# Two-stage transformer with spectral gating, attention and expert selection over batches

A Trainium2 kernel in raw Bass, and a series of changes to it. Each change is traced through the code, then its result is given.

The kernel runs two software-pipelined attention stages, `one` and `two`, over 16 batches. Each stage has an order string, and every engine walks the same list and runs its own part of each entry, with `OFF_1` and `OFF_2` shifting an entry to another batch. PSUM banks are handed round by `Ring` objects, in which `full` counts the tensor engine's fills and `free` counts the reads of each emptying engine. All ordering between engines is by semaphores, and each `Signal` in `primed` gets one starting increment so that the first pass can wait on a batch that does not exist. Weights and constants are loaded and memset at the start and are guarded by `loads`, `loads_first`, `setup_pool` and `setup_dve`.

## The inputs

The reference program's inputs, by name, type and shape:

~~~text
x: float32 [16, 1, 224, 224]
txt: float32 [16, 128, 192]
L0_tok_W: float32 [192, 256]
L0_attn_W_A: float32 [192, 12]
L0_attn_W_V: float32 [192, 192]
L0_attn_W_proj: float32 [192, 192]
L0_attn_b_proj: float32 [192]
L0_ffn_in_weight: float32 [768, 192]
L0_ffn_in_bias: float32 [768]
L0_ffn_out_weight: float32 [768, 192]
L1_attn_sc_token: float32 [1, 196, 192]
L1_attn_W_qkv: float32 [192, 576]
L1_attn_W_proj: float32 [192, 192]
L1_attn_b_proj: float32 [192]
L1_ffn_w_router: float32 [4, 192]
L1_ffn_gamma1: float32 [192]
L1_ffn_beta1: float32 [192]
L1_ffn_w1: float32 [1344, 192]
L1_ffn_b1: float32 [1344]
L1_ffn_w2: float32 [384, 960]
L1_ffn_b2: float32 [384]
~~~

## The kernel

This version passes the check below. Parts that the changes do not touch are left out, as marked.

~~~python
import numpy as np
import concourse.bass as bass
from concourse import mybir
from contextlib import ExitStack
B = 16
IMG, TXT, SC = 196, 128, 196
N = IMG + TXT
C = 192
P, T = 108, 3
KC = 96
KP = 128
H, D = 12, 16
NK1 = N + SC
TK1, KT1 = P, 5
LAST1 = NK1 - (KT1 - 1) * TK1
TK2, KT2 = P, T
FH = 768
FT = FH // 128
E, CAP = 4, N // 2
SCK = (128, C - 128)
PAD = 8 * ((CAP + 7) // 8) - CAP
ROUNDS = (CAP + PAD) // 8
NF = N // 2 + 1
FW = 82
SCALE = float(D) ** -0.5
Q_PARTS = (0, 0, 0, 1, 1, 2)
K_PARTS = (0, 1, 2, 0, 1, 0)
GROUPS = 3
NP = 12
EPS4, EPS5 = 1e-5, 1e-6
ORDER_1 = (
    "a ln2_1 m m m s v_0.0 s ln2_3 s s v_0.1 m s m p v_1.0 s recip s",
    "t2_0 m a s t2_1 m m s",
    "m s a s hid0 m hid1 pack2",
    "m hid2 shared hid3 s m s hid4 m m p norm a m",
    "hid5 m s s m proj4_0.0 m den proj4_0.1 s spread0 spread1 proj4_1 s s ln4_0 a s ln4_1 r ln4_2 hx s",
    "out_0.0 m m out_0.1 a m p out_0.2 ln4_3 out_0.3 m out_1.0 m out_1.1",
    "s m s ln3_0 tok.0 s tok.1 m m s hab t4_0 t4_1 ln3_1 s m a m log m s t5_0",
    "exp p m s s ln3_3 t5_1 s m s a",
    "s prob m t3_0 hc m s t3_1 a ln1_0 m qk0 m m qk1 s s qk2 s s ln1_1 p r",
    "s todram s prt a s s",
    "a s t1_0 t1_1 s s ln1_3 zv s",
    "val_0.0 zs val_0.1 s val_1 pack0 zt s m m m dft_0.0 m p pack1 m a m s m dft_0.1 m s m dft_1.0 m m",
    "m dft_1.1 s of s a s",
    "s m s m m a s inv_0.0 s m p s m s m s",
    "inv_0.1 inv_1.0 inv_1.1 s r proj_0.0 proj_0.1 proj_1 xload s ln2_0 a",
)
OFF_1 = {"den": -1, "recip": -1, "spread": -1, "norm": -1, "proj4": -1, "ln4": -1, "hx": -1, "t4": -1, "t5": -1,
         "log": -1, "exp": -1, "prob": -1, "prt": -1, "v": 0, "pack2": 0, "hab": 0,
         "t2": 1, "hid": 1, "out": 1, "hc": 1, "ln3": 1, "t3": 1, "qk": 1, "todram": 1, "pack0": 1, "pack1": 1,
         "tok": 2, "ln1": 2, "t1": 2, "zv": 2, "val": 2, "zs": 2, "zt": 2, "dft": 2, "of": 2, "inv": 2,
         "proj": 2, "ln2_0": 2, "ln2": 1, "xload": 3}
ORDER_2 = (
    "a m m m v_0.0 s m p den m s m pack2 v_0.1 m m s scale0 v_1.0 m scale1",
    "p spread0 s m s m m s s qk0 s spread1 s recip qk1 p r a s s todram qk2",
    "a s",
    "m m m s p s m out_0.0 yload s m m m s a s s norm m m p m out_0.1",
    "out_0.2 m s m out_0.3 s s pack0 a",
    "r p out_1.0 s out_1.1 s s a",
    "fin_0.0 s s m a s s p m",
    "fin_0.1 s s a m s s m fin_1.0 s m s p m m s hold end hid0 hid1 pack1 m m m s tload hid2 p m m",
    "a hid3 r hid4 hid5",
)
OFF_2 = {"den": -1, "recip": -1, "spread": -1, "norm": -1, "fin": -1, "end": -1, "v": 0, "out": 0, "pack2": 0,
         "tload": 0, "hold": -1, "yload": 2, "scale": 1, "qk": 1, "hid": 1, "todram": 1, "pack0": 1, "pack1": 1}
BY_DVE = ("zt", "inv", "proj", "out", "proj4", "log", "prt", "fin", "qk")
BY_ACT = ("tok", "t1", "zv", "val", "dft", "t2", "hid", "t3", "v", "t4", "t5")
def has(i, lo, hi):
    return not isinstance(i, int) or lo <= i <= hi
def stem(name):
    return name.rstrip("0123456789").rstrip("_") if name[:2] != "ln" else name[:3]
def number(name):
    tail = name[len(name.rstrip("0123456789")):]
    return int(tail) if tail else 0
def base(step):
    return step if step in BY_DVE + BY_ACT else stem(step)
class Signal:
    def __init__(self, sem, per, primed=1, first=0):
        self.sem, self.per, self.primed, self.first, self.passed = sem, per, primed, first, 0
    def at(self, i, n):
        return (i + self.primed) * self.per + n
class Ring:
    def __init__(self, name, banks, uses, signal, first):
        self.banks, self.nb, self.side, self.shared = banks, banks.shape[1], 0, ()
        self.start = {use: u for u, (use, _) in enumerate(uses)}
        self.uses = [who for _, who in uses]
        self.full = signal(name + "_full", len(uses), first=first)
        self.free = {e: signal(f"{name}_free_{e}", self.uses.count(e), first=first) for e in sorted(set(self.uses))}
    def passed(self, n):
        self.full.passed = n
        for e, s in self.free.items():
            s.passed = self.uses[:n].count(e)
# ... lines 93 to 103 left out
    def emptied_at(self, eng, i, u):
        s = self.free[self.uses[u]]
        eng.wait_ge(s.sem, s.at(i, self.uses[:u + 1].count(self.uses[u])))
    def filled(self, eng, i, use):
        eng.wait_ge(self.full.sem, self.full.at(i, self.start[use] + 1))
    def emptied(self, eng, i, use):
        self.emptied_at(eng, i, self.start[use])
    def bank(self, eng, i, use):
        u = self.start[use]
        if self.sharing(i):
            self.emptied_at(eng, i if u else i - 1, u - 1 if u else len(self.uses) - 1)
            return self.banks[:, self.side, :]
        if u >= self.nb:
            self.emptied_at(eng, i, u - self.nb)
        else:
            p = len(self.uses) - 1
            while p % self.nb != u % self.nb:
                p -= 1
            self.emptied_at(eng, i - 1, p)
        return self.banks[:, u % self.nb, :]
    def at(self, i, use):
        return self.banks[:, self.side if self.sharing(i) else self.start[use] % self.nb, :]
    def sharing(self, i):
        return isinstance(i, int) and i in self.shared
    def all_emptied(self, eng, i, n):
        for e, s in self.free.items():
            eng.wait_ge(s.sem, s.at(i, self.uses[:n].count(e)))
# ... lines 131 to 192 left out
    def live(self, item, i):
        kind, what, _ = item
        if kind == "p":
            return False
        if kind == "step":
            return what != "shared" and has(i + self.offsets[what if what in self.offsets else base(what)], 0, B - 1)
        return has({"s": i, "a": i - (what == GROUPS * self.kt - 1)}.get(kind, i + (what == 0 or kind == "m" and what[0] == 0)), 0, B - 1)
    def batch(self, i, q):
        return i if q else i + 1
def build(nc, A):
    fp32, bf16, i32 = mybir.dt.float32, mybir.dt.bfloat16, mybir.dt.int32
    ALU, ACT, AX = mybir.AluOpType, mybir.ActivationFunctionType, mybir.AxisListType
    ctx = ExitStack()
    with ctx:
        def sb(name, shape, dt=fp32):
            return ctx.enter_context(nc.sbuf_tensor(name, shape, dt))
        primed = []
        def signal(name, per=1, prime=1, first=0):
            s = Signal(ctx.enter_context(nc.semaphore(name)), per, prime - first, first)
            if per and prime:
                primed.append(s)
            return s
# ... lines 215 to 304 left out
        lin = ctx.enter_context(nc.psum_tensor("lin", [128, 2, 512], fp32))
        mps = ctx.enter_context(nc.psum_tensor("mps", [128, 3, 512], fp32))
        sps = ctx.enter_context(nc.psum_tensor("sps", [128, 2, 512], fp32))
        aps = ctx.enter_context(nc.psum_tensor("aps", [128, 512], fp32))
        def dram(name, shape, dt=fp32):
            return nc.dram_tensor(name, shape, dt, kind="Internal").ap()
# ... lines 311 to 323 left out
        PICKED = (range(B // 2 + 1, B - 1), range(1, 6))
# ... lines 325 to 358 left out
        def iteration(eng, who, i, att, quad, sums, maxima, rows, step):
            for n, entry in enumerate(att.items):
                first, last = (isinstance(i, int) and i == k for k in (att.first_pass, B))
                if not (first and n < att.begin or last and n >= att.end):
                    item(eng, who, i, att, quad, sums, maxima, rows, step, entry)
        def woven(i):
            def held(entry):
                kind, what, _ = entry
                if i == B - 1:
                    return kind == "m" and what[0] == 0 and ("r", 2, 0) not in passed
                return kind == "a" and what == two.kt - 1 and not any(x[1] == "proj4_1" for x in passed)
            passed, order = [], []
            rest = [(n, x) for n, x in enumerate(two.items) if i == B or n >= two.begin]
            for n, x in enumerate(one.items):
                if i == B and n >= one.end:
                    break
                passed.append(x)
                order.append((one, x))
                while rest and (0.1 + 0.9 * rest[0][0] / len(two.items)) * len(one.items) <= n and not held(rest[0][1]):
                    order.append((two, rest.pop(0)[1]))
            return order + [(two, x) for _, x in rest]
        def turn(eng, run_one, run_two, start=None):
            for i in (B - 1, B):
                if start:
                    start()
                for att, entry in woven(i):
                    if att is one:
                        run_one(i, entry)
                    else:
                        run_two(i - B, entry)
# ... lines 389 to 398 left out
        def second_loop(eng, run, after):
            for i in PICKED[1]:
                run(i)
                after.get(i, nothing)()
            with eng.Fori(PICKED[1][-1] + 1, B - 2) as i:
                run(i)
            for i in range(B - 2, B + 1):
                run(i)
        def nothing(*_):
            pass
        def comes_first(att, j):
            return att is two and isinstance(j, int) and j == 0
        loads_first, loads, setup_dve, setup_pe, setup_act, setup_pool, sc_first, sc_rest, sc_mid, sc_pieces, sc_scr, sc_pack = (
            signal(n, 0) for n in ("loads_first", "loads", "setup_dve", "setup_pe", "setup_act", "setup_pool", "sc_first",
                                   "sc_rest", "sc_mid", "sc_pieces", "sc_scr", "sc_pack"))
        x_in = signal("x_in", 48, prime=0)
        hab_ready = signal("hab_ready", 16)
        hc_ready = signal("hc_ready", 16)
        ln1_done = signal("ln1_done")
        ln2_done = signal("ln2_done")
        ln3_done = signal("ln3_done")
        ln4_done = signal("ln4_done", 2)
        spread_known = [signal(f"ln{n + 1}_spread") for n in range(4)]
# ... lines 422 to 438 left out
        tail_in = signal("tail_in", 32)
        yT_ready = signal("yT_ready", 2)
        fin_ready = signal("fin_ready")
        stored = signal("stored", 16)
        held = signal("held")
        dve_link = signal("dve_link", 0)
        gate_pe, gate_pool, gate_sp = signal("gate_pe", 0), signal("gate_pool", 0), signal("gate_sp", 0)
        MEMSETS_POOL, SETUP_POOL, SETUP_DVE = 13, 17, 9
        block = ctx.enter_context(nc.Block())
        FIRST = [(w_tok, A["w_tok"]), (ident, A["ident"]), (w_a, A["w_a"]), (w_v0, A["w_v0"]), (dft, A["dft"]),
                 (idft, A["idft"]), (w_p0, A["w_p0"])]
        LOADS = [
            (w_in, A["w_in"]), (b_in, A["b_in"]), (w_qkv, A["w_qkv"]), (w_out, A["w_out"]),
            (w_r, A["w_r"]), (gamma, A["gamma"]), (beta, A["beta"]), (w_p1, A["w_p1"]), (w_1, A["w_1"]),
            (cum, A["cum"]), (cum8, A["cum8"])]
        HALF = B * E // 2
        NFIRST, NLOAD = len(FIRST), len(LOADS) + 6
        w_2s = prob[:, 0:6, 0:C]
        w_2as = prob[:, 6:9, 0:C]
        def tiles2(bank):
            return bank.rearrange("p (t c) -> p t c", t=2)[:, :, 0:C]
        @block.sync
        def _(sp):
            for s in primed:
                sp.sem_inc(s.sem, s.at(s.first, 0) + s.passed)
            for dst, src in FIRST:
                sp.dma_start(dst.ap(), src).then_inc(loads_first.sem, 16)
            for dst, src in LOADS[:4]:
                sp.dma_start(dst.ap(), src).then_inc(loads.sem, 16)
            sp.dma_start(xS[0:KC, :, N:NK1], A["sc"]).then_inc(loads.sem, 16)
            for dst, src in LOADS[4:]:
                sp.dma_start(dst.ap(), src).then_inc(loads.sem, 16)
            sp.dma_start(w_2[:, :, :], A["w_2"][:, 0]).then_inc(loads.sem, 16)
            sp.dma_start(w_2s, A["w_2"][:, 1]).then_inc(loads.sem, 16)
            sp.dma_start(w_2a[:, :, :], A["w_2a"][0]).then_inc(loads.sem, 16)
            sp.dma_start(w_2as, A["w_2a"][1]).then_inc(loads.sem, 16)
            sp.dma_start(b_2[:, :, :], A["b_2"].partition_broadcast(P)).then_inc(loads.sem, 16)
            def shared_keys():
                sp.wait_ge(setup_pool.sem, MEMSETS_POOL)
                sp.wait_ge(sc_pieces.sem, 2)
                for m in range(2):
                    sp.dma_start(scr_k[:, 128 * m:128 * m + SCK[m], 0:SC].rearrange("s p n -> p s n"),
                                 piece[0:SCK[m], m, :, 0:SC]).then_inc(sc_scr.sem, 16)
                sp.wait_ge(sc_scr.sem, 32)
                for r, s in enumerate(K_PARTS):
                    sp.dma_start(kpack[r * D:(r + 1) * D, :, N:NK1],
                                 scr_k[s, :, 0:SC].rearrange("(d h) n -> d h n", d=D)).then_inc(sc_pack.sem, 16)
                sp.wait_ge(sc_pack.sem, 16 * 6)
            def to_dram(att, j):
                sp.wait_ge(att.pack_in[-1].sem, att.pack_in[-1].at(j - 1, 64))
                if comes_first(att, j):
                    sp.wait_ge(one.pack_in[-1].sem, one.pack_in[-1].at(B - 1, 64))
                for m, p1 in ((0, 128), (1, 64)):
                    sp.wait_ge(att.third.sem, att.third.at(j, m + 1))
                    for r, n in ((0, 3), (3, 2), (5, 1)):
                        sp.dma_start(scr_q[r:r + n, 128 * m:128 * m + p1, :].rearrange("s p n -> p s n"),
                                     piece[0:p1, m, Q_PARTS[r]:Q_PARTS[r] + 1, :].broadcast_to([p1, n, N])).then_inc(att.scr_in.sem, 16)
                for m, p0, c0, c1 in ((1, 64, 0, 64), (2, 0, 64, C)):
                    sp.wait_ge(att.third.sem, att.third.at(j, m + 1))
                    sp.dma_start(scr_k[:, c0:c1, :].rearrange("s p n -> p s n"),
                                 piece[p0:128, m, :, :]).then_inc(att.scr_in.sem, 16)
            def pack(att, j, q):
                sp.wait_ge(att.scr_in.sem, att.scr_in.at(j, 128))
                sp.sem_inc(gate_sp.sem)
                sp.wait_ge(att.exped.sem, att.exped.at(j - 1, 4 * att.kt * (q + 1)))
                if comes_first(att, j):
                    sp.wait_ge(one.exped.sem, one.exped.at(B - 1, 4 * KT1 * (q + 1)))
                sp.dma_start(qpack[0:6 * D, 4 * q:4 * q + 4, 0:N],
                             scr_q.rearrange("s (d h) n -> (s d) h n", d=D)[:, 4 * q:4 * q + 4, :]).then_inc(att.pack_in[q].sem, 16)
                for r, n in ((0, 3), (3, 2), (5, 1)):
                    sp.dma_start(kpack[r * D:(r + n) * D, 4 * q:4 * q + 4, 0:N],
                                 scr_k[0:n].rearrange("s (d h) n -> (s d) h n", d=D)[:, 4 * q:4 * q + 4, :]
                                 ).then_inc(att.pack_in[q].sem, 16)
            def denominators(att, name, k, j):
# ... lines 513 to 524 left out
                else:
# ... lines 526 to 529 left out
                    for hd in range(4):
                        n = 32 if hd == 0 and att is one else D
                        sp.dma_start(bc[32 * hd:32 * hd + n, :, :], rec_d[hd].partition_broadcast(n)).then_inc(att.bc_in.sem, 16)
            def first_step(name, k, c, what, j, i):
                if name == "shared":
# ... lines 535 to 541 left out
                elif name == "hc":
                    front.emptied(sp, i, "out_1")
                    sp.wait_ge(hab_ready.sem, hab_ready.at(j - 1, 16))
                    sp.dma_start(hc[:, :, :], h[:, :, :]).then_inc(hc_ready.sem, 16)
                elif name == "hab":
                    front.emptied(sp, i, "proj4_1")
                    sp.wait_ge(hc_ready.sem, hc_ready.at(j, 16))
                    sp.dma_start(hab[:, :, :], hc[:, :, :]).then_inc(hab_ready.sem, 16)
                elif name == "hx":
                    sp.wait_ge(hx_ready.sem, hx_ready.at(j, 1))
# ... lines 552 to 559 left out
            def counts(j):
                for k, a, b, e in ((0, 0, 24, 0), (0, 24, 48, 1), (0, 48, 96, 2), (1, 0, 96, 3), (1, 96, 97, 0)):
                    sp.dma_start(cntb[a:b, k, :], cnt_d[j, e].partition_broadcast(b - a)).then_inc(moe_in.sem, 16)
            def fetch_picks(k):
                sp.wait_ge(spilled.sem, spilled.at(B // 2 * (k + 1) - 1, 48))
                sp.dma_start(pall[HALF * k:HALF * (k + 1), :], pr_d[HALF * k:HALF * (k + 1), :]).then_inc(picks_in.sem, 16)
            def store_picks(k):
                sp.wait_ge(picked.sem, 4 * k + 3)
                sp.dma_start(cnt_d.rearrange("b e n -> (b e) n")[HALF * k:HALF * (k + 1), :],
                             cntall[HALF * k:HALF * (k + 1), :]).then_inc(picks_out.sem, 16)
                sp.wait_ge(picked.sem, 4 * k + 4)
                sp.dma_start(gm_d[:, :, B * 4 * k:B * 4 * (k + 1)], gmall[:, :, B * 4 * k:B * 4 * (k + 1)]).then_inc(picks_out.sem, 16)
                sp.wait_ge(picks_out.sem, 32 * (k + 1))
            def begin_second():
                store_picks(0)
                sp.dma_start(yB[:, :, :], y_d[0]).then_inc(moe_in.sem, 16)
                counts(0)
# ... lines 577 to 599 left out
            second_loop(sp, lambda i: iteration(sp, "sp", i, two, *none, second_step), {PICKED[1][-1]: lambda: store_picks(1)})
            sp.wait_ge(stored.sem, stored.at(B - 1, 16))
        @block.gpsimd
        def _(pool):
            def load_x(j):
                pool.dma_start(pT[:, :, :], A["x"][j]).then_inc(x_in.sem, 16)
                pool.dma_start(hin[IMG - P:P, 1, :], A["txt"][j, 0:2 * P - IMG, :]).then_inc(x_in.sem, 16)
                pool.dma_start(hin[:, 2, :], A["txt"][j, 2 * P - IMG:TXT, :]).then_inc(x_in.sem, 16)
            load_x(0)
            for n, (x, value) in enumerate(((of[64:KP, :, :, :], 0.0), (aT[KC:KP, :, :], 0.0), (aT[KC:KC + 1, :, :], 1.0),
                                            (xS[KC:KP, :, :], 0.0), (v1[:, :, :, :], 0.0),
                                            (kpack[KC:KP, :, :], 0.0), (yA[KC:KP, :, :], 0.0),
                                            (v1[:, 0:KT1 - 1, :, D:D + 1], 1.0), (v1[0:LAST1, KT1 - 1, :, D:D + 1], 1.0),
                                            (kpack[6 * D:6 * D + 3, :, :], 1.0), (yA[KC:KC + 1, :, :], 1.0),
                                            (bc[:, :, :], 1.0), (minus_half[:, :, :], -0.5))):
                if n:
                    pool.wait_ge(setup_pool.sem, n)
                nc.gpsimd.memset(x, value).then_inc(setup_pool.sem, 1)
            pool.wait_ge(setup_pool.sem, MEMSETS_POOL)
            def shared_pieces():
                for m, p in enumerate(SCK):
                    pool.wait_ge(sc_rest.sem, m + 1)
                    nc.gpsimd.tensor_copy(piece[0:p, m, 1, 0:SC], rest[0:p, m, 0:SC]).then_inc(sc_mid.sem, 1)
                    pool.wait_ge(sc_mid.sem, m + 1)
                    nc.gpsimd.tensor_tensor(piece[0:p, m, 2, 0:SC], rest[0:p, m, 0:SC], piece[0:p, m, 1, 0:SC],
                                            ALU.subtract).then_inc(sc_pieces.sem, 1)
            def both_layers():
                pool.wait_ge(loads.sem, 16 * NLOAD)
                nc.gpsimd.tensor_tensor(w_2[:, :, :], w_2[:, :, :], w_2s, ALU.add).then_inc(setup_pool.sem, 1)
                nc.gpsimd.tensor_tensor(w_2a[:, :, :], w_2a[:, :, :], w_2as, ALU.add).then_inc(setup_pool.sem, 1)
                nc.gpsimd.tensor_tensor(b_2[:, 0], b_2[:, 0], b_2[:, 1], ALU.add).then_inc(setup_pool.sem, 1)
                pool.wait_ge(setup_pool.sem, SETUP_POOL - 1)
                nc.gpsimd.memset(prob[KC:KP, :, :], 0.0).then_inc(setup_pool.sem, 1)
                pool.wait_ge(setup_pool.sem, SETUP_POOL)
            def parts(att, ring, j, i, m):
                ring.emptied(pool, i, f"qk{m}")
                pool.wait_ge(att.scr_in.sem, att.scr_in.at(j, 0))
                if comes_first(att, j):
                    pool.wait_ge(one.scr_in.sem, one.scr_in.at(B - 1, 128))
                pool.sem_inc(gate_pool.sem)
                nc.gpsimd.tensor_copy(piece[:, m, 1, :], rest[:, m, :]).then_inc(att.second.sem, 1)
                pool.wait_ge(att.second.sem, att.second.at(j, m + 1))
                nc.gpsimd.tensor_tensor(piece[:, m, 2, :], rest[:, m, :], piece[:, m, 1, :],
                                        ALU.subtract).then_inc(att.third.sem, 1)
            def reciprocal_roots(n, j):
                pool.wait_ge(spread_known[n].sem, spread_known[n].at(j, 1))
                pool.sem_inc(gate_pool.sem)
                nc.gpsimd.tensor_scalar(vars4[:, n, 0], mean[n][:, :, 1], EPS4, None, ALU.add).then_inc(vars_known[n].sem, 1)
                if n == 3:
                    nc.gpsimd.tensor_scalar(vars4[:, n, 1], mean[n][:, :, 1], 1.0 + EPS5, EPS4 * EPS5, ALU.mult,
                                            ALU.add).then_inc(vars_known[n].sem, 1)
                w = 2 if n == 3 else 1
                pool.wait_ge(vars_known[n].sem, vars_known[n].at(j, w))
                nc.gpsimd.tensor_tensor(root[n][:, 0:w, :], vars4[:, n, 0:w, :], minus_half[:, 0:w, :],
                                        ALU.pow).then_inc(root_known[n].sem, 1)
            def first_step(name, k, c, what, j, i):
                if name == "shared":
                    shared_pieces()
                    both_layers()
                elif name in ("ln1", "ln2", "ln3", "ln4"):
                    if k == 1:
                        reciprocal_roots(number(name) - 1, j)
                elif name == "xload":
                    front.filled(pool, i, "tok")
                    pool.wait_ge(ln1_done.sem, ln1_done.at(j - 1, 1))
                    front.emptied(pool, i, "proj_1")
                    pool.sem_inc(gate_pool.sem)
                    load_x(j)
                elif name == "hx":
                    pool.wait_ge(ln4_done.sem, ln4_done.at(j, 1))
                    pool.wait_ge(spilled.sem, spilled.at(j, 0))
                    nc.gpsimd.tensor_tensor(hx[:, :, :], ha[:, :, :], xna[:, :, :], ALU.add).then_inc(hx_ready.sem, 1)
                elif name == "qk":
                    parts(one, front, j, i, k)
            def second_step(name, k, c, what, j, i):
                if name == "qk":
                    parts(two, moe, j, i, k)
                elif name == "hold":
                    moe.emptied(pool, i - 1, "out_1")
                    if comes_first(two, j):
                        pool.wait_ge(hab_ready.sem, hab_ready.at(B - 1, 16))
                    pool.wait_ge(fin_ready.sem, fin_ready.at(j - 1, 1))
                    pool.sem_inc(gate_pool.sem)
                    nc.gpsimd.tensor_copy(acc2[:, :, :], acc[:, :, :]).then_inc(held.sem, 1)
            none = (nothing,) * 4
            first_loop(pool, lambda i: iteration(pool, "pool", i, one, *none, first_step), {})
            turn(pool, lambda i, x: item(pool, "pool", i, one, *none, first_step, x), lambda i, x: item(pool, "pool", i, two, *none, second_step, x))
            second_loop(pool, lambda i: iteration(pool, "pool", i, two, *none, second_step), {})
            pool.wait_ge(x_in.sem, x_in.at(B - 1, 48))
        @block.scalar
        def _(act):
            def shared_keys():
                for m, p in enumerate(SCK):
                    act.wait_ge(setup_pe.sem, m + 1)
                    nc.scalar.copy(piece[0:p, m, 0, 0:SC], mps[0:p, m, 0:SC]).then_inc(sc_first.sem, 1)
                act.wait_ge(setup_pool.sem, MEMSETS_POOL)
                for m, p in enumerate((TK1, LAST1)):
                    act.wait_ge(setup_pe.sem, m + 3)
                    nc.scalar.copy(v1[0:p, KT1 - 2 + m, :, 0:D],
                                   sps[0:p, m, 0:C].rearrange("p (h d) -> p h d", d=D)).then_inc(setup_act.sem, 1)
            def transposed(ring, i, what, dst, k):
                ring.filled(act, i, what)
                nc.scalar.copy(dst[0:KC, k, 0:N], ring.at(i, what)[0:KC, 0:N]).then_inc(ring.free["act"].sem, 1)
            def hidden(ring, i, what, f, bias):
                ring.filled(act, i, what)
                nc.scalar.activation(g[:, f, :], ring.at(i, what)[:, 0:N], ACT.Gelu,
                                     bias=b_in[:, f:f + 1] if bias else 0.0).then_inc(ring.free["act"].sem, 1)
            def first_parts(att, ring, j, i, what, m):
                ring.filled(act, i, what)
                if att is one and isinstance(j, int) and j == 0:
                    act.wait_ge(sc_scr.sem, 32)
                if comes_first(att, j):
                    act.wait_ge(one.scr_in.sem, one.scr_in.at(B - 1, 128))
                act.wait_ge(att.scr_in.sem, att.scr_in.at(j, 0))
                nc.scalar.copy(piece[:, m, 0, :], ring.at(i, what)[:, 0:N]).then_inc(att.first.sem, 1)
            def values(att, ring, j, i, what, k):
                act.wait_ge(att.summed.sem, att.summed.at(j, 0))
# ... lines 717 to 722 left out
                done.then_inc(ring.free["act"].sem, 1)
            def by_two(ring, i, what, k, dst):
                tiles = slice(0, 2) if k == 0 else slice(2, 3)
                ring.filled(act, i, what)
                nc.scalar.copy(dst[0:P, tiles, 0:C], tiles2(ring.at(i, what))[0:P, 0:2 - k]).then_inc(ring.free["act"].sem, 1)
            def first_step(name, k, c, what, j, i):
                if name == "shared":
# ... lines 730 to 787 left out
            def quad(att, i, n):
                if att is one and isinstance(i, int) and i == 0 and n == 0:
                    act.wait_ge(setup_pool.sem, SETUP_POOL)
                if comes_first(att, i) and n == 0:
                    act.wait_ge(one.summed.sem, one.summed.at(B - 1, one.units))
# ... lines 793 to 808 left out
            def rows(att, i, q):
                att.mps.filled(act, i, ("r", q))
                act.wait_ge(att.rows_in.sem, att.rows_in.at(att.batch(i, q), 16 * q))
                if q == 0 and comes_first(att, att.batch(i, q)):
                    act.wait_ge(one.rows_in.sem, one.rows_in.at(B - 1, 16 * GROUPS))
                nc.scalar.copy(mT[:, :], att.mps.at(i, ("r", q))[0:12, 0:N // 2].bitcast(bf16)).then_inc(att.mps.free["act"].sem, 1)
                att.mps.emptied(act, i, ("r", q))
                act.dma_start(qpack[6 * D:6 * D + 3, 4 * q:4 * q + 4, :], mT[:, :]).then_inc(att.rows_in.sem, 16)
            first_loop(act, lambda i: iteration(act, "act", i, one, quad, sums, nothing, rows, first_step),
                       {-2: lambda: act.wait_ge(loads.sem, 16 * NLOAD)})
            turn(act, lambda i, x: item(act, "act", i, one, quad, sums, nothing, rows, first_step, x),
                 lambda i, x: item(act, "act", i, two, quad, sums, nothing, rows, second_step, x))
            second_loop(act, lambda i: iteration(act, "act", i, two, quad, sums, nothing, rows, second_step), {})
        @block.vector
        def _(dve):
            for x in (xT1[KC:KP, :, :], vz[KC:KP, :, :], xT2[KC:KP, :, :], qpack[KC:KP, :, :], cntb[:, :, :],
                      selall[:, :], gateall[:, :], work[:, :]):
                nc.vector.memset(x, 0.0).then_inc(setup_dve.sem, 1)
            dve.wait_ge(setup_dve.sem, SETUP_DVE - 1)
            def shared_keys():
                dve.wait_ge(loads_first.sem, 16 * NFIRST)
                nc.vector.tensor_copy(identb[:, :], ident[:, :]).then_inc(setup_dve.sem, 1)
                for m, p in enumerate(SCK):
                    dve.wait_ge(sc_first.sem, m + 1)
                    nc.vector.tensor_tensor(rest[0:p, m, 0:SC], mps[0:p, m, 0:SC], piece[0:p, m, 0, 0:SC],
                                            ALU.subtract).then_inc(sc_rest.sem, 1)
            links = [0]
            def link(ins):
                links[0] += 1
                ins.then_inc(dve_link.sem, 1)
                dve.wait_ge(dve_link.sem, links[0])
            def restart():
                links[0] = 0
                dve.sem_clear(dve_link.sem)
            def statistics(src):
                for t in range(T):
                    done = nc.vector.bn_stats(st[:, t, :], src[:, t, :])
                link(done)
            def variances(n):
                for t in range(T):
                    done = nc.vector.bn_aggr(mean[n][:, t, :], st[:, t, :])
                done.then_inc(spread_known[n].sem, 1)
            def normalised(src, dst, n, scales):
                for t in range(T):
                    done = nc.vector.tensor_scalar(dst[:, t, :], src[:, t, :], mean[n][:, t, 0:1], scales[:, t:t + 1],
                                                   ALU.subtract, ALU.mult)
                return done
            def layernorm(step, j, n, src, dst, signals):
                if step == 0:
                    statistics(src)
                elif step == 1:
                    variances(n)
                else:
                    dve.wait_ge(root_known[n].sem, root_known[n].at(j, 1))
                    normalised(src, dst, n, root[n][:, 0]).then_inc(signals.sem, 1)
            def residual(ring, i, what, k, dst, add):
                ring.filled(dve, i, what)
                t = slice(0, 2) if k == 0 else slice(2, 3)
                nc.vector.tensor_tensor(dst[:, t, :], tiles2(ring.at(i, what))[0:P, 0:2 - k, :], add[:, t, :],
                                        ALU.add).then_inc(ring.free["dve"].sem, 1)
            def rests(att, ring, j, i, what, m):
                ring.filled(dve, i, what)
                dve.wait_ge(att.first.sem, att.first.at(j, m + 1))
                if att is one and isinstance(j, int) and j == 0:
                    dve.wait_ge(sc_pieces.sem, 2)
                if comes_first(att, j):
                    dve.wait_ge(one.third.sem, one.third.at(B - 1, 3))
                dve.wait_ge(att.third.sem, att.third.at(j - 1, m + 1))
                nc.vector.tensor_tensor(rest[:, m, :], ring.at(i, what)[:, 0:N], piece[:, m, 0, :],
                                        ALU.subtract).then_inc(ring.free["dve"].sem, 1)
            def invert(att, j):
                dve.wait_ge(att.den_in.sem, att.den_in.at(j, 16))
                dve.wait_ge(att.rec_out.sem, att.rec_out.at(j - 1, 16))
                if comes_first(att, j):
                    dve.wait_ge(one.rec_out.sem, one.rec_out.at(B - 1, 16))
                nc.vector.reciprocal(drec[:, :], dsm[:, :]).then_inc(att.inverted.sem, 1)
            def normalise(att, j, nav):
                dve.wait_ge(att.bc_in.sem, att.bc_in.at(j, 64))
                for x, q0, q1 in nav:
                    done = nc.vector.tensor_tensor(x, av[:, q0:q1, :], bc[:, q0:q1, :], ALU.mult)
                done.then_inc(att.normed.sem, 1)
# ... lines 890 to 941 left out
                    def times(dst, part, other):
                        return nc.vector.tensor_tensor(
                            dst.rearrange("p f (h d) -> p f h d", d=D),
                            vf[:, part, :, 0:C].rearrange("p f (h d) -> p f h d", d=D),
                            vf[:, other, :, C:C + H].rearrange("p f (h a) -> p f h a", a=1).broadcast_to([FW, 2, H, D]),
                            ALU.mult)
# ... lines 948 to 1043 left out
            def second_step(name, k, c, what, j, i):
# ... lines 1045 to 1054 left out
                elif name == "out":
                    if k == 0:
                        dve.wait_ge(held.sem, held.at(j - 1, 1))
                    moe.filled(dve, i, what)
                    for t in range(2 - k):
# ... lines 1060 to 1066 left out
                elif name == "fin":
                    dve.wait_ge(held.sem, held.at(j, 1))
                    residual(moe, i, what, k, acc2, acc2)
                elif name == "end":
# ... lines 1071 to 1077 left out
            def run_one(i):
                restart()
                iteration(dve, "dve", i, one, nothing, nothing, maxima, nothing, first_step)
            def run_two(i):
                restart()
                iteration(dve, "dve", i, two, nothing, nothing, maxima, nothing, second_step)
            first_loop(dve, run_one, {PICKED[0][-1]: lambda: counts_out(0)})
            turn(dve, lambda i, x: item(dve, "dve", i, one, nothing, nothing, maxima, nothing, first_step, x),
                 lambda i, x: item(dve, "dve", i, two, nothing, nothing, maxima, nothing, second_step, x), restart)
            second_loop(dve, run_two, {PICKED[1][-1]: lambda: counts_out(1)})
        @block.tensor
        def _(pe):
            mm = nc.tensor.matmul
            pe.wait_ge(loads_first.sem, 16 * NFIRST)
            pe.wait_ge(setup_dve.sem, SETUP_DVE - 1)
            pe.wait_ge(setup_pool.sem, 3)
            def weights_in():
                pe.wait_ge(loads.sem, 16 * NLOAD)
                pe.wait_ge(setup_pool.sem, MEMSETS_POOL)
            def shared_keys():
                for m, p in enumerate(SCK):
                    for k in range(2):
                        done = mm(mps[0:p, m, 0:SC], w_qkv[:, k, C + m * 128:C + m * 128 + p], xS[:, k, N:NK1],
                                  start=k == 0, stop=k == 1)
                    done.then_inc(setup_pe.sem, 1)
                for m, p in enumerate((TK1, LAST1)):
                    for k in range(2):
                        done = mm(sps[0:p, m, 0:C], xS[:, k, N + m * TK1:N + m * TK1 + p], w_qkv[:, k, 2 * C:],
                                  start=k == 0, stop=k == 1)
                    done.then_inc(setup_pe.sem, 1)
            def shared_in():
                pe.wait_ge(setup_dve.sem, SETUP_DVE)
                pe.wait_ge(setup_act.sem, 2)
                pe.wait_ge(sc_rest.sem, 2)
                pe.wait_ge(sc_pack.sem, 16 * 6)
            def transposes(ring, i, what, k, src):
                b = ring.bank(pe, i, what)
                for t in range(T):
                    done = nc.tensor.transpose(b[0:KC, t * P:(t + 1) * P],
                                               src[:, t, k * KC:(k + 1) * KC], ident[0:P, 0:P])
                done.then_inc(ring.full.sem, 1)
            def by_token(ring, i, what, t, acts, weights, rows, last):
                b = ring.bank(pe, i, what) if t % 2 == 0 else ring.at(i, what)
                for k, (x, w) in enumerate(zip(acts, weights)):
                    done = mm(tiles2(b)[0:rows, t % 2, :], x[:, t * rows:(t + 1) * rows], w,
                              start=k == 0, stop=k == len(acts) - 1)
                if last:
                    done.then_inc(ring.full.sem, 1)
            def by_token_half(ring, i, what, t, half, acts, weights, last):
                b = ring.bank(pe, i, what) if t % 2 == 0 and half == 0 else ring.at(i, what)
                for k in range(3 * half, 3 * half + 3):
                    done = mm(tiles2(b)[0:P, t % 2, :], acts[k][:, t * P:(t + 1) * P], weights[k],
                              start=k == 0, stop=k == 5)
                if last:
                    done.then_inc(ring.full.sem, 1)
            def by_channel(ring, i, what, m, x, w, c0, size):
                b = ring.bank(pe, i, what)
                c = c0 + m * size
                for k in range(2):
                    done = mm(b[0:size, 0:N], w[:, k, c:c + size], x[:, k, 0:N], start=k == 0, stop=k == 1)
                done.then_inc(ring.full.sem, 1)
# ... lines 1139 to 1184 left out
            def rows(att, i, q):
# ... lines 1186 to 1191 left out
                done.then_inc(att.mps.full.sem, 1)
            def pair(x, w, c0=0):
                return [x[:, k, :] for k in range(2)], [w[:, k, c0:] for k in range(2)]
            def first_step(name, k, c, what, j, i):
# ... lines 1196 to 1204 left out
                    for f in range(2):
                        done = mm(tiles2(b)[0:n, c, :], pT[:, f, c * P:c * P + n], w_tok[:, f, :],
                                  start=f == 0, stop=f == 1)
                    if last:
                        done.then_inc(front.full.sem, 1)
                elif name == "t1":
                    pe.wait_ge(ln1_done.sem, ln1_done.at(j, 1))
                    transposes(front, i, what, k, xn1)
                elif name == "zv":
                    front.emptied(pe, i, "t1_1")
                    b = front.bank(pe, i, what)
                    for f in range(2):
                        done = mm(b[0:H, 0:N], w_a[:, f, :], xT1[:, f, :], start=f == 0, stop=f == 1)
                    done.then_inc(front.full.sem, 1)
                elif name == "val":
                    front.emptied(pe, i, "t1_1")
                    by_token(front, i, what, 2 * k + c, *pair(xT1, w_v0), P, last)
                elif name == "zt":
                    b = front.bank(pe, i, what)
# ... lines 1224 to 1328 left out
def kernel(**inputs):
# ... lines 1330 to 1334 left out
    def rows(w, r):
        return w.reshape(-1, r, w.shape[1]).transpose(1, 0, 2)
    def padded(w, axis=0):
        pad = [(0, 0)] * w.ndim
        pad[axis] = (0, KP - w.shape[axis])
        return _np.pad(w, pad)
    def by_heads(w):
        w = _np.pad(w.reshape(GROUPS, 4, D, C), ((0, 0), (0, 0), (0, 32 - D), (0, 0)))
        return w.reshape(GROUPS, 128, C).transpose(1, 0, 2)
    def with_bias(w, b, p, k):
        w = w.copy()
        w[p, k] = b
        return w
# ... lines 1348 to 1391 left out
    for name, v in arrays.items():
        v = _np.ascontiguousarray(v)
        ins[f"in_{name}"] = v
        aps[name] = nc.dram_tensor(f"in_{name}", v.shape, _mybir.dt.from_np(v.dtype), kind="ExternalInput").ap()
    aps["out"] = nc.dram_tensor("out_0", (B, N, C), _mybir.dt.float32, kind="ExternalOutput").ap()
# ... lines 1397 to 1400 left out
~~~

## The check

Each version is built for the chip and then run in the instruction-level simulator with its race detector on. The run must end, and the outputs must be finite and agree with the reference within bounds. A version can fail by a data race (a PSUM bank conflict among them), a semaphore race, a deadlock, NaN or inf, wrong values, a read of memory that it has not written, or a refusal by the build. The simulator fills memory that was never written with NaN and refuses most reads of bytes that still belong to an earlier tile.

## Change 1, to the kernel above

~~~diff
--- before.py
+++ after.py
@@ -408,8 +408,8 @@
             pass
         def comes_first(att, j):
             return att is two and isinstance(j, int) and j == 0
-        loads_first, loads, setup_dve, setup_pe, setup_act, setup_pool, sc_first, sc_rest, sc_mid, sc_pieces, sc_scr, sc_pack = (
-            signal(n, 0) for n in ("loads_first", "loads", "setup_dve", "setup_pe", "setup_act", "setup_pool", "sc_first",
+        loads_tok, loads_first, loads, setup_dve, setup_pe, setup_act, setup_pool, sc_first, sc_rest, sc_mid, sc_pieces, sc_scr, sc_pack = (
+            signal(n, 0) for n in ("loads_tok", "loads_first", "loads", "setup_dve", "setup_pe", "setup_act", "setup_pool", "sc_first",
                                    "sc_rest", "sc_mid", "sc_pieces", "sc_scr", "sc_pack"))
         x_in = signal("x_in", 48, prime=0)
         hab_ready = signal("hab_ready", 16)
@@ -445,7 +445,8 @@
         gate_pe, gate_pool, gate_sp = signal("gate_pe", 0), signal("gate_pool", 0), signal("gate_sp", 0)
         MEMSETS_POOL, SETUP_POOL, SETUP_DVE = 13, 17, 9
         block = ctx.enter_context(nc.Block())
-        FIRST = [(w_tok, A["w_tok"]), (ident, A["ident"]), (w_a, A["w_a"]), (w_v0, A["w_v0"]), (dft, A["dft"]),
+        TOKENS = [(w_tok, A["w_tok"]), (ident, A["ident"])]
+        FIRST = [(w_a, A["w_a"]), (w_v0, A["w_v0"]), (dft, A["dft"]),
                  (idft, A["idft"]), (w_p0, A["w_p0"])]
         LOADS = [
             (w_in, A["w_in"]), (b_in, A["b_in"]), (w_qkv, A["w_qkv"]), (w_out, A["w_out"]),
@@ -459,8 +460,8 @@
             return bank.rearrange("p (t c) -> p t c", t=2)[:, :, 0:C]
         @block.sync
         def _(sp):
-            for s in primed:
-                sp.sem_inc(s.sem, s.at(s.first, 0) + s.passed)
+            for dst, src in TOKENS:
+                sp.dma_start(dst.ap(), src).then_inc(loads_tok.sem, 16)
             for dst, src in FIRST:
                 sp.dma_start(dst.ap(), src).then_inc(loads_first.sem, 16)
             for dst, src in LOADS[:4]:
@@ -606,16 +607,18 @@
                 pool.dma_start(hin[IMG - P:P, 1, :], A["txt"][j, 0:2 * P - IMG, :]).then_inc(x_in.sem, 16)
                 pool.dma_start(hin[:, 2, :], A["txt"][j, 2 * P - IMG:TXT, :]).then_inc(x_in.sem, 16)
             load_x(0)
-            for n, (x, value) in enumerate(((of[64:KP, :, :, :], 0.0), (aT[KC:KP, :, :], 0.0), (aT[KC:KC + 1, :, :], 1.0),
-                                            (xS[KC:KP, :, :], 0.0), (v1[:, :, :, :], 0.0),
-                                            (kpack[KC:KP, :, :], 0.0), (yA[KC:KP, :, :], 0.0),
-                                            (v1[:, 0:KT1 - 1, :, D:D + 1], 1.0), (v1[0:LAST1, KT1 - 1, :, D:D + 1], 1.0),
-                                            (kpack[6 * D:6 * D + 3, :, :], 1.0), (yA[KC:KC + 1, :, :], 1.0),
-                                            (bc[:, :, :], 1.0), (minus_half[:, :, :], -0.5))):
-                if n:
-                    pool.wait_ge(setup_pool.sem, n)
-                nc.gpsimd.memset(x, value).then_inc(setup_pool.sem, 1)
-            pool.wait_ge(setup_pool.sem, MEMSETS_POOL)
+            FEW = ((of[64:KP, :, :, :], 0.0), (aT[KC:KP, :, :], 0.0), (aT[KC:KC + 1, :, :], 1.0), (minus_half[:, :, :], -0.5))
+            REST = ((xS[KC:KP, :, :], 0.0), (v1[:, :, :, :], 0.0), (kpack[KC:KP, :, :], 0.0), (yA[KC:KP, :, :], 0.0),
+                    (v1[:, 0:KT1 - 1, :, D:D + 1], 1.0), (v1[0:LAST1, KT1 - 1, :, D:D + 1], 1.0),
+                    (kpack[6 * D:6 * D + 3, :, :], 1.0), (yA[KC:KC + 1, :, :], 1.0), (bc[:, :, :], 1.0))
+            def memsets(sets, done):
+                for n, (x, value) in enumerate(sets):
+                    if n + done:
+                        pool.wait_ge(setup_pool.sem, n + done)
+                    nc.gpsimd.memset(x, value).then_inc(setup_pool.sem, 1)
+                pool.wait_ge(setup_pool.sem, done + len(sets))
+            memsets(FEW, 0)
+            assert len(FEW) + len(REST) == MEMSETS_POOL
             def shared_pieces():
                 for m, p in enumerate(SCK):
                     pool.wait_ge(sc_rest.sem, m + 1)
@@ -659,6 +662,9 @@
                 elif name in ("ln1", "ln2", "ln3", "ln4"):
                     if k == 1:
                         reciprocal_roots(number(name) - 1, j)
+                        if name == "ln1" and isinstance(i, int) and i == -2:
+                            pool.wait_ge(root_known[0].sem, root_known[0].at(j, 1))
+                            memsets(REST, len(FEW))
                 elif name == "xload":
                     front.filled(pool, i, "tok")
                     pool.wait_ge(ln1_done.sem, ln1_done.at(j - 1, 1))
@@ -688,6 +694,8 @@
             pool.wait_ge(x_in.sem, x_in.at(B - 1, 48))
         @block.scalar
         def _(act):
+            for s in primed:
+                act.sem_inc(s.sem, s.at(s.first, 0) + s.passed)
             def shared_keys():
                 for m, p in enumerate(SCK):
                     act.wait_ge(setup_pe.sem, m + 1)
@@ -826,7 +834,7 @@
                 nc.vector.memset(x, 0.0).then_inc(setup_dve.sem, 1)
             dve.wait_ge(setup_dve.sem, SETUP_DVE - 1)
             def shared_keys():
-                dve.wait_ge(loads_first.sem, 16 * NFIRST)
+                dve.wait_ge(loads_tok.sem, 16 * len(TOKENS))
                 nc.vector.tensor_copy(identb[:, :], ident[:, :]).then_inc(setup_dve.sem, 1)
                 for m, p in enumerate(SCK):
                     dve.wait_ge(sc_first.sem, m + 1)
@@ -1088,7 +1096,7 @@
         @block.tensor
         def _(pe):
             mm = nc.tensor.matmul
-            pe.wait_ge(loads_first.sem, 16 * NFIRST)
+            pe.wait_ge(loads_tok.sem, 16 * len(TOKENS))
             pe.wait_ge(setup_dve.sem, SETUP_DVE - 1)
             pe.wait_ge(setup_pool.sem, 3)
             def weights_in():
@@ -1211,6 +1219,8 @@
                     pe.wait_ge(ln1_done.sem, ln1_done.at(j, 1))
                     transposes(front, i, what, k, xn1)
                 elif name == "zv":
+                    if isinstance(i, int) and i == -2:
+                        pe.wait_ge(loads_first.sem, 16 * NFIRST)
                     front.emptied(pe, i, "t1_1")
                     b = front.bank(pe, i, what)
                     for f in range(2):
~~~

The change loads `w_tok` and `ident` under a new `loads_tok`, delays the `loads_first` wait to `zv`, defers nine Pool memsets until after the first `ln1_1`, and moves semaphore priming to `scalar`. Two things are to be checked: whether every reader or writer of the `REST` regions is ordered after those memsets, and whether every tensor engine read of a `FIRST` weight follows the `loads_first` wait.

`setup_pool` counts four memsets from `FEW` and nine from `REST`, each after the first behind a wait for the count before it, 13 in all. Pool begins `REST` after `root_known[0].at(j, 1)`, so its `pow` has finished too; the Trainium skill's GPSIMD page says that successive Pool instructions are no barrier between the Q7 cores. The users wait for the whole count: `weights_in` and the sync and scalar `shared_keys` wait for `MEMSETS_POOL`, and `quad` of batch 0 waits for 17. Transfers into `xS[0:KC, ...]` and `kpack` rows 0 to 95 miss partitions 96 to 127. The tensor engine's opening wait for 3 still covers `of` and both `aT` memsets.

`loads_tok` gets 2 × 16, and the tensor engine waits for 32 before `tok` and `t1`. `FIRST` holds five weights, 80 counts. `zv`, `val`, `dft`, `inv` and `proj` share offset 2, so batch 0 of each falls in pass -2, where `ORDER_1` puts `zv` and its wait first. The priming amounts are unchanged; only the engine that adds them is another. Both places hold.

Verdict: it passes the check.

Result: the version passed the check.

## Change 2, on top of change 1

This one passes the check and is taken as given; later changes start from it.

~~~diff
--- before.py
+++ after.py
@@ -29,21 +29,21 @@
 NP = 12
 EPS4, EPS5 = 1e-5, 1e-6
 ORDER_1 = (
-    "a ln2_1 m m m s v_0.0 s ln2_3 s s v_0.1 m s m p v_1.0 s recip s",
-    "t2_0 m a s t2_1 m m s",
-    "m s a s hid0 m hid1 pack2",
-    "m hid2 shared hid3 s m s hid4 m m p norm a m",
-    "hid5 m s s m proj4_0.0 m den proj4_0.1 s spread0 spread1 proj4_1 s s ln4_0 a s ln4_1 r ln4_2 hx s",
-    "out_0.0 m m out_0.1 a m p out_0.2 ln4_3 out_0.3 m out_1.0 m out_1.1",
-    "s m s ln3_0 tok.0 s tok.1 m m s hab t4_0 t4_1 ln3_1 s m a m log m s t5_0",
-    "exp p m s s ln3_3 t5_1 s m s a",
-    "s prob m t3_0 hc m s t3_1 a ln1_0 m qk0 m m qk1 s s qk2 s s ln1_1 p r",
-    "s todram s prt a s s",
-    "a s t1_0 t1_1 s s ln1_3 zv s",
-    "val_0.0 zs val_0.1 s val_1 pack0 zt s m m m dft_0.0 m p pack1 m a m s m dft_0.1 m s m dft_1.0 m m",
-    "m dft_1.1 s of s a s",
-    "s m s m m a s inv_0.0 s m p s m s m s",
-    "inv_0.1 inv_1.0 inv_1.1 s r proj_0.0 proj_0.1 proj_1 xload s ln2_0 a",
+    "den ln2_1 m m m spread0 a s s v_0.0",
+    "m s m s m p s v_0.1 s ln2_3 recip m m v_1.0 s s t2_0 a pack2 s",
+    "s a m s t2_1 s m m m s shared hid0 hid1",
+    "m m hid2 p hid3 hid4 hid5 norm m s m a s",
+    "m spread1 proj4_0.0 proj4_0.1 m proj4_1 s out_0.0 ln4_0 s out_0.1 out_0.2 ln4_1 s out_0.3 ln4_2 a s s r",
+    "m out_1.0 p m m m out_1.1 ln4_3 m a t4_0 ln3_0 t4_1 m s m s tok.0",
+    "ln3_1 m s tok.1 m m s t5_0 ln3_3 hab m s a",
+    "hc t5_1 log p s exp m m t3_0 t3_1 m prob hx s s m m qk0 m ln1_0 s qk1 s qk2 m s s a s ln1_1 todram s prt s s s p",
+    "r a s",
+    "a s s t1_0 t1_1 ln1_3",
+    "a",
+    "s zv s val_0.0 val_0.1 zs s val_1 m s m s zt m m m s dft_0.0 m p s m dft_0.1 m m s m dft_1.0 m m m s dft_1.1 m a",
+    "of pack0 s s a m s s m",
+    "m s a s inv_0.0 m p s",
+    "s pack1 inv_0.1 s inv_1.0 inv_1.1 r a s proj_0.0 xload proj_0.1 proj_1 ln2_0 s",
 )
 OFF_1 = {"den": -1, "recip": -1, "spread": -1, "norm": -1, "proj4": -1, "ln4": -1, "hx": -1, "t4": -1, "t5": -1,
          "log": -1, "exp": -1, "prob": -1, "prt": -1, "v": 0, "pack2": 0, "hab": 0,
@@ -834,7 +834,7 @@
                 nc.vector.memset(x, 0.0).then_inc(setup_dve.sem, 1)
             dve.wait_ge(setup_dve.sem, SETUP_DVE - 1)
             def shared_keys():
-                dve.wait_ge(loads_tok.sem, 16 * len(TOKENS))
+                dve.wait_ge(loads_first.sem, 16 * NFIRST)
                 nc.vector.tensor_copy(identb[:, :], ident[:, :]).then_inc(setup_dve.sem, 1)
                 for m, p in enumerate(SCK):
                     dve.wait_ge(sc_first.sem, m + 1)
~~~

## Change 3, on top of change 2

~~~diff
--- before.py
+++ after.py
@@ -834,7 +834,7 @@
                 nc.vector.memset(x, 0.0).then_inc(setup_dve.sem, 1)
             dve.wait_ge(setup_dve.sem, SETUP_DVE - 1)
             def shared_keys():
-                dve.wait_ge(loads_first.sem, 16 * NFIRST)
+                dve.wait_ge(loads_tok.sem, 16 * len(TOKENS))
                 nc.vector.tensor_copy(identb[:, :], ident[:, :]).then_inc(setup_dve.sem, 1)
                 for m, p in enumerate(SCK):
                     dve.wait_ge(sc_first.sem, m + 1)
~~~

The change makes the vector engine's `shared_keys` wait for `loads_tok` at `16 * len(TOKENS)` instead of `loads_first` before it copies `ident` into `identb`. Two things are to be checked: whether that `loads_tok` count guarantees that `ident` has landed before the copy, and whether every later vector engine access is ordered without the removed `loads_first` wait.

`TOKENS` holds `w_tok` and `ident`, and each transfer adds 16 to `loads_tok`. The Trainium skill's DMA page says that only the full count means that all data has landed; 32 is the full count of both, so `ident` is in place when the copy into `identb` starts. Sync issues these two transfers first and without a wait, so the count is reached.

The removed wait covered `w_a`, `w_v0`, `dft`, `idft` and `w_p0`. The tensor engine has its own wait for 80 at `zv` in pass -2. Pool's `both_layers` waits for 16 counts of `setup_pool`, nine of them from the `REST` memsets at `ln1_1` of pass -2, which stands behind `shared` in the list; so `shared` belongs to a later pass. By then the vector engine has emptied the `zt`, `inv` and `proj` banks of batch 0 through `ring.filled`, and those were filled after `zv`. It already stands behind `loads_first`. Inside `shared_keys` each subtraction waits for `sc_first` at `m + 1`, and the copy still brings `setup_dve` to 9 for `shared_in`.

Verdict: it passes the check.

Result: the version passed the check.

## Change 4, on top of change 2

~~~diff
--- before.py
+++ after.py
@@ -36,14 +36,14 @@
     "m spread1 proj4_0.0 proj4_0.1 m proj4_1 s out_0.0 ln4_0 s out_0.1 out_0.2 ln4_1 s out_0.3 ln4_2 a s s r",
     "m out_1.0 p m m m out_1.1 ln4_3 m a t4_0 ln3_0 t4_1 m s m s tok.0",
     "ln3_1 m s tok.1 m m s t5_0 ln3_3 hab m s a",
-    "hc t5_1 log p s exp m m t3_0 t3_1 m prob hx s s m m qk0 m ln1_0 s qk1 s qk2 m s s a s ln1_1 todram s prt s s s p",
+    "hc t5_1 log s exp m m t3_0 t3_1 m prob hx s s m m qk0 m ln1_0 s qk1 s qk2 m s s a s ln1_1 todram s prt s s s p",
     "r a s",
     "a s s t1_0 t1_1 ln1_3",
     "a",
-    "s zv s val_0.0 val_0.1 zs s val_1 m s m s zt m m m s dft_0.0 m p s m dft_0.1 m m s m dft_1.0 m m m s dft_1.1 m a",
+    "s zv s val_0.0 val_0.1 zs p s val_1 m s m s zt m m m s dft_0.0 m p s m dft_0.1 m m s m dft_1.0 m m m s dft_1.1 m a",
     "of pack0 s s a m s s m",
-    "m s a s inv_0.0 m p s",
-    "s pack1 inv_0.1 s inv_1.0 inv_1.1 r a s proj_0.0 xload proj_0.1 proj_1 ln2_0 s",
+    "m s a s inv_0.0 m s",
+    "s pack1 inv_0.1 s inv_1.0 inv_1.1 r a p s proj_0.0 xload proj_0.1 proj_1 ln2_0 s",
 )
 OFF_1 = {"den": -1, "recip": -1, "spread": -1, "norm": -1, "proj4": -1, "ln4": -1, "hx": -1, "t4": -1, "t5": -1,
          "log": -1, "exp": -1, "prob": -1, "prt": -1, "v": 0, "pack2": 0, "hab": 0,
@@ -51,15 +51,15 @@
          "tok": 2, "ln1": 2, "t1": 2, "zv": 2, "val": 2, "zs": 2, "zt": 2, "dft": 2, "of": 2, "inv": 2,
          "proj": 2, "ln2_0": 2, "ln2": 1, "xload": 3}
 ORDER_2 = (
-    "a m m m v_0.0 s m p den m s m pack2 v_0.1 m m s scale0 v_1.0 m scale1",
-    "p spread0 s m s m m s s qk0 s spread1 s recip qk1 p r a s s todram qk2",
+    "a m m m v_0.0 s m den m s m pack2 v_0.1 m m s scale0 v_1.0 m scale1",
+    "spread0 s m s m m s s qk0 s spread1 s recip p p p qk1 r a s s todram qk2",
     "a s",
-    "m m m s p s m out_0.0 yload s m m m s a s s norm m m p m out_0.1",
+    "m m m s s m out_0.0 p yload p s m m m s a s s norm m m m out_0.1",
     "out_0.2 m s m out_0.3 s s pack0 a",
-    "r p out_1.0 s out_1.1 s s a",
-    "fin_0.0 s s m a s s p m",
-    "fin_0.1 s s a m s s m fin_1.0 s m s p m m s hold end hid0 hid1 pack1 m m m s tload hid2 p m m",
-    "a hid3 r hid4 hid5",
+    "r out_1.0 s out_1.1 s s a",
+    "fin_0.0 s s m a s s m p",
+    "p fin_0.1 s s a m s s m fin_1.0 s m s m m s hold end p hid0 hid1 pack1 m m m s tload hid2 m m",
+    "a p hid3 r hid4 hid5",
 )
 OFF_2 = {"den": -1, "recip": -1, "spread": -1, "norm": -1, "fin": -1, "end": -1, "v": 0, "out": 0, "pack2": 0,
          "tload": 0, "hold": -1, "yload": 2, "scale": 1, "qk": 1, "hid": 1, "todram": 1, "pack0": 1, "pack1": 1}
@@ -374,7 +374,7 @@
                     break
                 passed.append(x)
                 order.append((one, x))
-                while rest and (0.1 + 0.9 * rest[0][0] / len(two.items)) * len(one.items) <= n and not held(rest[0][1]):
+                while rest and (-0.039 + 1.111 * rest[0][0] / len(two.items)) * len(one.items) <= n and not held(rest[0][1]):
                     order.append((two, rest.pop(0)[1]))
             return order + [(two, x) for _, x in rest]
         def turn(eng, run_one, run_two, start=None):
@@ -460,8 +460,8 @@
             return bank.rearrange("p (t c) -> p t c", t=2)[:, :, 0:C]
         @block.sync
         def _(sp):
-            for dst, src in TOKENS:
-                sp.dma_start(dst.ap(), src).then_inc(loads_tok.sem, 16)
+            for s in primed:
+                sp.sem_inc(s.sem, s.at(s.first, 0) + s.passed)
             for dst, src in FIRST:
                 sp.dma_start(dst.ap(), src).then_inc(loads_first.sem, 16)
             for dst, src in LOADS[:4]:
@@ -664,6 +664,7 @@
                         reciprocal_roots(number(name) - 1, j)
                         if name == "ln1" and isinstance(i, int) and i == -2:
                             pool.wait_ge(root_known[0].sem, root_known[0].at(j, 1))
+                            pool.wait_ge(ln1_done.sem, ln1_done.at(j, 1))
                             memsets(REST, len(FEW))
                 elif name == "xload":
                     front.filled(pool, i, "tok")
@@ -834,7 +835,7 @@
                 nc.vector.memset(x, 0.0).then_inc(setup_dve.sem, 1)
             dve.wait_ge(setup_dve.sem, SETUP_DVE - 1)
             def shared_keys():
-                dve.wait_ge(loads_first.sem, 16 * NFIRST)
+                dve.wait_ge(loads_tok.sem, 16 * len(TOKENS))
                 nc.vector.tensor_copy(identb[:, :], ident[:, :]).then_inc(setup_dve.sem, 1)
                 for m, p in enumerate(SCK):
                     dve.wait_ge(sc_first.sem, m + 1)
~~~

The change moves `p` entries, alters `woven`'s spacing, replaces the `TOKENS` transfers in the `sync` block with a priming loop, adds an `ln1_done` wait before the `REST` memsets, and makes `identb` wait on `loads_tok`. Two things are to be checked: whether each semaphore in `primed` is primed exactly once, and whether `loads_tok` reaches `16 * len(TOKENS)` with `w_tok` and `ident` loaded.

The version it starts from primes in the `scalar` block, and that loop stays. The sync loop adds `s.at(s.first, 0) + s.passed` a second time. For `spread_known[0]`, with `per` 1 and `first` 0, each loop adds 1, so the semaphore stands at 2 with no work done. `reciprocal_roots(0, 0)` waits for `spread_known[n].at(j, 1)`, (0 + 1) × 1 + 1 = 2, which priming alone now meets. Pool, with only the DMA starts of `load_x(0)` and the four `FEW` memsets ahead of `ln1_1`, goes on to read `mean[0]` in its first `tensor_scalar`, although `bn_aggr` in `variances(0)` has not written it.

`loads_tok` is raised only by the `TOKENS` transfers, which this diff removes. It stays at 0 against 32, so the tensor engine never passes its opening wait and no `tok` matmul ever runs. That would end as a deadlock, but a deadlock shows only once every engine has stopped. The scalar engine's early bank reads wait for the end of its loop, where `tail_in` to `held` follow `spread_known`. Pool reads the unwritten `mean[0]` before either.

Verdict: it reads memory that it has not written, or goes out of bounds.

Result: the version read memory that it had not written, or went out of bounds.

~~~text
RuntimeError: Attempt to read data for sbuf tensor mean0 (id: 38) accessed memory that's uninitialized
~~~
